# A change to a kernel

A Trainium2 kernel in raw Bass. Each change is traced through the code before it is run; then its result is given, and at the end why.

## The inputs

From the reference program:

~~~python
kernel_name = 'mk_gnn_resnorm_d1_gnn_r32_bd027d'
_drawn_inputs = setup_inputs
def setup_inputs(seed: int=0):
    np.random.seed(seed)
    _w = jnp.asarray
    def _rec_inputs():
        import jax
        import jax.numpy as jnp
        _gk = jax.random.key(seed)
        x = -0.000202 + 1 * jax.random.normal(jax.random.fold_in(_gk, 1), (50000, 128), jnp.float32)
        _s = jax.random.randint(jax.random.fold_in(_gk, 2), (12500,), 0, 50000, jnp.int32)
        _d = jax.random.randint(jax.random.fold_in(_gk, 3), (12500,), 0, 50000, jnp.int32)
        _loop = jnp.arange(50000, dtype=jnp.int32)
        src = jnp.concatenate([_s, _d, _loop])
        dst = jnp.concatenate([_d, _s, _loop])
        _o = jnp.argsort(dst, stable=True)
        src = src[_o]
        dst = dst[_o]
        return (x, src, dst)
    x, src, dst = _rec_inputs()
    def _L0_gnn_setup():
        import jax, jax.numpy as jnp
        import numpy as np
        NUM_LAYERS = 4
        HIDDEN = 128
        N_NODES = 50000
        N_EDGES = 25000
        def _gru_cell(inp, h, w_ih, w_hh, b_ih, b_hh):
            gi = inp @ w_ih.T + b_ih
            gh = h @ w_hh.T + b_hh
            i_r, i_z, i_n = jnp.split(gi, 3, axis=-1)
            h_r, h_z, h_n = jnp.split(gh, 3, axis=-1)
            r = jax.nn.sigmoid(i_r + h_r)
            z = jax.nn.sigmoid(i_z + h_z)
            n = jnp.tanh(i_n + r * h_n)
            return (1.0 - z) * n + z * h
        key = jax.random.key(seed)
        ks = jax.random.split(key, 8)
        s = 1.0 / np.sqrt(HIDDEN)
        node_embed = jax.random.normal(ks[0], (N_NODES, HIDDEN), dtype=jnp.float32)
        edge_index = jax.random.randint(ks[1], (2, N_EDGES), 0, N_NODES, dtype=jnp.int64)
        weight = jax.random.normal(ks[2], (NUM_LAYERS, HIDDEN, HIDDEN), dtype=jnp.float32) * s
        w_ih = jax.random.normal(ks[3], (3 * HIDDEN, HIDDEN), dtype=jnp.float32) * s
        w_hh = jax.random.normal(ks[4], (3 * HIDDEN, HIDDEN), dtype=jnp.float32) * s
        b_ih = jax.random.normal(ks[5], (3 * HIDDEN,), dtype=jnp.float32) * s
        b_hh = jax.random.normal(ks[6], (3 * HIDDEN,), dtype=jnp.float32) * s
        return {'node_embed': node_embed, 'edge_index': edge_index, 'weight': weight, 'w_ih': w_ih, 'w_hh': w_hh, 'b_ih': b_ih, 'b_hh': b_hh}
    _L0_gnn_all = _L0_gnn_setup()
    _L0_gnn_in = {k: v for k, v in _L0_gnn_all.items() if k in ('weight', 'w_ih', 'w_hh', 'b_ih', 'b_hh')}
    del _L0_gnn_all
    return {'x': x, 'src': src, 'dst': dst, 'L0_gnn_weight': _L0_gnn_in['weight'], 'L0_gnn_w_ih': _L0_gnn_in['w_ih'], 'L0_gnn_w_hh': _L0_gnn_in['w_hh'], 'L0_gnn_b_ih': _L0_gnn_in['b_ih'], 'L0_gnn_b_hh': _L0_gnn_in['b_hh']}
def setup_inputs(seed=0):
    import zlib
    import numpy as np
    out = dict(_drawn_inputs(seed))
    spreads = {}
    factors = {}
    for name, (base, spread) in spreads.items():
        noise = np.random.default_rng([zlib.crc32(name.encode()), seed]).standard_normal(out[name].shape)
        drawn = base * np.exp(spread * noise) if base else spread * noise
        out[name] = jnp.asarray(drawn.astype(out[name].dtype))
    for name, factor in factors.items():
        out[name] = (out[name] * factor).astype(out[name].dtype)
    return out
~~~

## The kernel

This version passes the check below. Parts that the changes do not touch are left out, as marked.

~~~python
from contextlib import ExitStack
import concourse.bass as bass
from concourse import mybir
F32 = mybir.dt.float32
F32R = mybir.dt.float32r
I32 = mybir.dt.int32
ALU = mybir.AluOpType
ACT = mybir.ActivationFunctionType
P = 128
D = 128
ROWS = 80
RPP = 5
BLK = ROWS * RPP
TILES = 2
CAP = TILES * P
RING = 5
CHUNK = 120
WCH = 7
WIN = CHUNK * WCH
EPS = 1e-5
V_DIAG = 2
V_ROWS = 10
V_BIAS = 11
V_WEIGHTS = V_BIAS + 1
V_SLOTS = V_WEIGHTS + 9 + 2 * (CAP // 8) - 1 + 3
V_TABLES = V_SLOTS + 1
V_CHECKS = V_TABLES + 3
V_FLAG = V_CHECKS + 1
def build(nc, x, src, dst, weight, w_ih, w_hh, b_ih, b_hh, out):
    N = x.shape[0]
    E = src.shape[0]
    L = weight.shape[0]
    NB = N // BLK
    GROUPS = NB // RING
    EP = NB
    EC = E // EP
    CPR = EC // CHUNK
    NCH = E // CHUNK
    assert NB * BLK == N and GROUPS * RING == NB and EP * EC == E and CPR * CHUNK == EC and NB <= P
    edge_sum = nc.dram_tensor("edge_sum", [N, D], F32, kind="Internal").ap()
    states = [x] + [nc.dram_tensor(f"state_{l}", [N, D], F32, kind="Internal").ap() for l in range(1, L)]
    def rows_of(t, b):
        v = t.rearrange("(b p k) f -> b p (k f)", p=ROWS, k=RPP)
        return v[bass.ds(b, 1), :, :].rearrange("b p m -> (b p) m")
    ctx = ExitStack()
    with ctx:
        def sb(name, shape, dt=F32):
            return ctx.enter_context(nc.sbuf_tensor(name, shape, dt))
        def ps(name, cols):
            return ctx.enter_context(nc.psum_tensor(name, [P, cols], F32))
        def sem(name):
            return ctx.enter_context(nc.semaphore(name))
# ... lines 53 to 90 left out
        before = sb("before", [CHUNK, CHUNK])
# ... lines 92 to 104 left out
        gath = sb("gath", [P, RING, TILES, D])
        g_hi = sb("g_hi", [P, RING, TILES, D], F32R)
# ... lines 107 to 125 left out
        x_rows = sb("x_rows", [ROWS, RING, RPP * D])
# ... lines 127 to 152 left out
        s_xld = [sem(f"x_rows_loaded_{u}") for u in range(RING)]
        s_gath = [sem(f"edges_gathered_{u}") for u in range(RING)]
        s_store = [sem(f"rows_stored_{u}") for u in range(RING)]
        s_pH = sem("h_transposed")
        s_hT = sem("h_copied")
        s_hhi = sem("h_high_parts")
        s_hlo = sem("h_low_parts")
        s_ghi = sem("gathered_high_parts")
        s_glo = sem("gathered_low_parts")
        s_ahi = sem("agg_high_parts")
        s_alo = sem("agg_low_parts")
        s_sel = sem("selection_built")
        s_pA = sem("edges_summed")
        s_agg = sem("agg_made")
        s_R = sem("r_product")
# ... lines 168 to 198 left out
        block = ctx.enter_context(nc.Block())
        def blocks(eng, step):
            for u in range(RING):
                step(0, u, u == 0, False)
            with eng.Fori(1, GROUPS - 1) as i:
                for u in range(RING):
                    step(i, u, False, False)
            for u in range(RING):
                step(GROUPS - 1, u, False, u == RING - 1)
        def after(i, u, k=1):
            i, u = i + (u + k) // RING, (u + k) % RING
            return RING * i + u, u, i
        def exists(i, u, k):
            return not isinstance(i, int) or RING * i + u + k < NB
        def one_by_one(eng, step):
            step(0, True)
            with eng.Fori(1, NB) as b:
                step(b, False)
        @block.sync
        def _(sp):
            sp.dma_start(dst_i[0:EP, :], dst.rearrange("(p j) -> p j", p=EP)).then_inc(s_edges, 16)
            sp.dma_start(src_i[0:EP, :], src.rearrange("(p j) -> p j", p=EP)).then_inc(s_edges, 16)
            sp.wait_ge(s_const, 1)
            sp.dma_start(nxt_i[0:EP - 1, :],
                         dst[1:1 + (EP - 1) * EC].rearrange("(p j) -> p j", j=EC)).then_inc(s_edges, 16)
            sp.dma_start(nxt_i[EP - 1:EP, 0:EC - 1],
                         dst[1 + (EP - 1) * EC:E].rearrange("(p j) -> p j", p=1)).then_inc(s_edges, 16)
            sp.dma_start(w_in[:, :, :], weight.rearrange("l i o -> i l o")).then_inc(s_w, 16)
            sp.dma_start(wih_in[:, :, :], w_ih.rearrange("(c o) k -> o c k", c=3)).then_inc(s_w, 16)
            sp.dma_start(whh_in[:, :, :], w_hh.rearrange("(c o) k -> o c k", c=3)).then_inc(s_w, 16)
            sp.dma_start(bih[:, :], b_ih.rearrange("(c o) -> o c", c=3), allow_slow_non_contiguous=True).then_inc(s_w, 16)
            sp.dma_start(bhh[:, :], b_hh.rearrange("(c o) -> o c", c=3), allow_slow_non_contiguous=True).then_inc(s_w, 16)
            def load(l, b, u):
                sp.dma_start(h_rows[:, u, :], rows_of(states[l], b)).then_inc(s_load[u], 16)
                if l == L - 1:
                    sp.dma_start(x_rows[:, u, :], rows_of(x, b)).then_inc(s_xld[u], 16)
            def store(l, b, u):
                sp.wait_ge(s_o, l * NB + b + 1)
                to = out if l == L - 1 else states[l + 1]
                sp.dma_start(rows_of(to, b), o_rows[:, u, :]).then_inc(s_store[u], 16)
            def fast_path():
                for l in range(L):
                    if l:
                        for u in range(RING):
                            sp.wait_ge(s_store[u], 16 * GROUPS * l)
                        sp.wait_ge(s_pH, l * NB)
                    for u in range(RING):
                        load(l, u, u)
                    with sp.Fori(0, GROUPS - 1) as i:
                        for u in range(RING):
                            b = RING * i + u
                            store(l, b, u)
                            load(l, b + RING, u)
                    for u in range(RING):
                        store(l, NB - RING + u, u)
                for u in range(RING):
                    sp.wait_ge(s_store[u], 16 * GROUPS * L)
            def general_path():
                for l in range(L):
                    if l:
                        sp.wait_ge(s_store[0], 16 * NB * l)
                    with sp.Fori(0, NB) as b:
                        sp.dma_start(rows_of(edge_sum, b), zeros[:, :]).then_inc(s_sum0, 16)
                    sp.wait_ge(s_sum0, 16 * NB * (l + 1))
                    def edge_row(r, first):
                        if not (first and l == 0):
                            sp.wait_ge(s_esc, 16 * (l * NCH + r))
                            sp.nop(nofuse=True)
                        for arr, to in ((src, e_src), (dst, e_dst)):
                            rows = arr.rearrange("(r j o) -> r j o", j=CHUNK, o=1)
                            sp.dma_start(to[:, :], rows[bass.ds(r, 1), :, :].rearrange("r j o -> (r j) o")).then_inc(s_eld[l], 16)
                    edge_row(0, True)
                    with sp.Fori(1, NCH) as r:
                        edge_row(r, False)
                    sp.wait_ge(s_esc, 16 * NCH * (l + 1))
                    def one(b, first):
                        if not (first and l == 0):
                            sp.wait_ge(s_store[0], 16 * (l * NB + b))
                            sp.nop(nofuse=True)
                        load(l, b, 0)
                        sp.dma_start(y_rows[:, 1, :], rows_of(edge_sum, b)).then_inc(s_agld, 16)
                        store(l, b, 0)
                    one_by_one(sp, one)
                sp.wait_ge(s_store[0], 16 * NB * L)
            sp.wait_ge(s_v, V_FLAG)
            flag = sp.value_load(flag_i[0:1, 0:1])
            with sp.If(flag == 0):
                fast_path()
            with sp.Else():
                general_path()
        @block.gpsimd
        def _(pool):
            nc.gpsimd.memset(nxt_i[:, :], N).then_inc(s_const, 1)
            nc.gpsimd.memset(ones[:, :], 1.0).then_inc(s_const, 1)
            nc.gpsimd.memset(ident[:, :], 0.0).then_inc(s_zero, 1)
            nc.gpsimd.iota(node_of_col[:, :], [[1, RPP], [RPP, ROWS]], base=0, channel_multiplier=0,
                           allow_small_or_imprecise_dtypes=True).then_inc(s_const, 1)
            nc.gpsimd.iota(blk_start[:, :], [[0, 1]], base=0, channel_multiplier=BLK,
                           allow_small_or_imprecise_dtypes=True).then_inc(s_const, 1)
            pool.wait_ge(s_zero, 1)
            nc.gpsimd.affine_select(out=ident[:, :], in_=ident[:, :], compare_op=ALU.not_equal, fill=1.0, base=0,
                                    pattern=[[-1, P]], channel_multiplier=1).then_inc(s_const, 1)
            nc.gpsimd.memset(win_dst[:, :], -1).then_inc(s_zero, 1)
            nc.gpsimd.memset(win_src[:, :], 0).then_inc(s_zero, 1)
            nc.gpsimd.memset(gath[:, :, :, :], 0.0).then_inc(s_zero, 1)
            nc.gpsimd.memset(mhalf[:, :], -0.5).then_inc(s_zero, 1)
            nc.gpsimd.memset(zeros[:, :], 0.0).then_inc(s_zero, 1)
            nc.gpsimd.memset(before[:, :], 1.0).then_inc(s_zero, 1)
            pool.wait_ge(s_zero, 7)
            nc.gpsimd.affine_select(out=before[:, :], in_=before[:, :], compare_op=ALU.is_gt, fill=0.0, base=0,
                                    pattern=[[-1, CHUNK]], channel_multiplier=1).then_inc(s_zero, 1)
            pool.wait_ge(s_v, V_ROWS)
# ... lines 311 to 317 left out
            last_node = pool.to_reg(N - 1)
            def split_h(l, b, u):
                pool.wait_ge(s_hhi, l * NB + b + 1)
                nc.gpsimd.tensor_tensor(h_lo[:, u, :], hT[:, u, :], h_hi[:, u, :].bitcast(F32),
                                        ALU.subtract).then_inc(s_hlo, 1)
            def root(l, b, u):
                pool.wait_ge(s_eps, b + 1)
                nc.gpsimd.tensor_tensor(rstd[:, u, :], veps[:, u, :], mhalf[:, :], ALU.pow).then_inc(s_rstd, 1)
            def fast_path():
                for l in range(L):
                    if l:
                        for u in range(RING):
                            pool.wait_ge(s_store[u], 16 * GROUPS * l)
                    def gather(b, u, used):
                        g = l * NB + b
                        if used:
                            pool.wait_ge(s_glo, g - RING + 1)
                            pool.nop(nofuse=True)
                        nc.gpsimd.tensor_copy(idx[:, :, u:u + 1], edge_src[:, :, bass.ds(b, 1)]).then_inc(s_idx, 1)
                        pool.wait_ge(s_idx, g + 1)
                        pool.nop(nofuse=True)
                        for j in range(TILES):
                            pool.indirect_dma_start(
                                out=gath[:, u, j, :], out_offset=None, in_=states[l],
                                in_offset=bass.IndirectOffsetOnAxis(ap=idx[:, j, u:u + 1], axis=0),
                                bounds_check=last_node, oob_is_err=False).then_inc(s_gath[u], 16)
                    def split_gathered(b, u, gathers, used):
                        g = l * NB + b
                        if used:
                            pool.wait_ge(s_pA, g - RING + 1)
                        pool.wait_ge(s_gath[u], 16 * TILES * gathers)
                        pool.nop(nofuse=True)
                        nc.gpsimd.tensor_copy(g_hi[:, u, :, :], gath[:, u, :, :]).then_inc(s_ghi, 1)
                        pool.wait_ge(s_ghi, g + 1)
                        nc.gpsimd.tensor_tensor(g_lo[:, u, :, :], gath[:, u, :, :], g_hi[:, u, :, :].bitcast(F32),
                                                ALU.subtract).then_inc(s_glo, 1)
                    def step(i, u, first, last):
                        if first:
                            for v in range(RING - 1):
                                gather(v, v, l > 0)
                            split_h(l, 0, 0)
                            split_gathered(0, 0, GROUPS * l + 1, l > 0)
                            split_h(l, 1, 1)
                        if exists(i, u, RING - 1):
                            nb, nu, ni = after(i, u, RING - 1)
                            gather(nb, nu, l > 0 or not isinstance(ni, int) or ni > 0)
                        if not last:
                            nb, nu, ni = after(i, u)
                            split_gathered(nb, nu, GROUPS * l + ni + 1, l > 0 or not isinstance(ni, int) or ni > 0)
                        if exists(i, u, 2):
                            split_h(l, *after(i, u, 2)[:2])
                        if l == L - 1:
                            if not first:
                                root(l, *after(i, u, -1)[:2])
                            if last:
                                root(l, RING * i + u, u)
                    blocks(pool, step)
            def general_path():
                for l in range(L):
                    def edge_row(r, first):
                        k = l * NCH + r
                        pool.wait_ge(s_eld[l], 2 * 16 * (r + 1))
                        pool.nop(nofuse=True)
                        for frm, at, to in ((states[l], e_src, e_rows), (edge_sum, e_dst, e_old)):
                            pool.indirect_dma_start(out=to[:, :], out_offset=None, in_=frm,
                                                    in_offset=bass.IndirectOffsetOnAxis(ap=at[:, :], axis=0),
                                                    bounds_check=last_node, oob_is_err=False).then_inc(s_ego[l], 16)
                        pool.wait_ge(s_ev, 5 * (k + 1))
                        pool.nop(nofuse=True)
                        pool.indirect_dma_start(out=edge_sum, in_=e_new[:, :], in_offset=None,
                                                out_offset=bass.IndirectOffsetOnAxis(ap=e_at[:, :], axis=0),
                                                bounds_check=last_node, oob_is_err=False).then_inc(s_esc, 16)
                    edge_row(0, True)
                    with pool.Fori(1, NCH) as r:
                        edge_row(r, False)
                    def one(b, first):
                        split_h(l, b, 0)
                        if l == L - 1:
                            root(l, b, 0)
                    one_by_one(pool, one)
            pool.wait_ge(s_v, V_FLAG)
            flag = pool.value_load(flag_i[0:1, 0:1])
            with pool.If(flag == 0):
                fast_path()
            with pool.Else():
                general_path()
        @block.tensor
        def _(pe):
# ... lines 406 to 415 left out
            for l, bank in enumerate((pZ, pHN, pIN, pH)):
                nc.tensor.matmul(bank[:, 0:3 * D], wT[:, l, :], wihT[:, :], start=True, stop=True).then_inc(s_wf, 1)
            pe.wait_ge(s_v, V_DIAG)
            for m in range(CPR):
                c = m * P
                last = nc.tensor.matmul(pO[0:NB, c:c + EP], ones[0:EP, 0:NB], diag[0:EP, m, 0:EP], start=True, stop=True)
            last.then_inc(s_bc, 1)
            pe.wait_ge(s_v, V_SLOTS)
            for j in range(TILES):
                nc.tensor.transpose(pA[:, j * NB:(j + 1) * NB], slot_dl[0:NB, j * P:(j + 1) * P], ident[0:NB, 0:NB])
            for j in range(TILES):
                last = nc.tensor.transpose(pA[:, (TILES + j) * NB:(TILES + j + 1) * NB],
                                           slot_src[0:NB, j * P:(j + 1) * P], ident[0:NB, 0:NB])
            last.then_inc(s_tab, 1)
            pe.wait_ge(s_v, V_CHECKS)
            pe.wait_ge(s_wfc, L)
            nc.tensor.matmul(pR[0:1, 0:1], checks[0:NB, :], ones[0:NB, 0:1], start=True, stop=True).then_inc(s_flag, 1)
            def at_least(s, value, start):
                if not start:
                    pe.wait_ge(s, value)
            def turn_h(l, b, u, loads, start):
                g = l * NB + b
                pe.wait_ge(s_load[u], 16 * loads)
                at_least(s_hhi, g, start)
                for k in range(RPP):
                    last = nc.tensor.transpose(pH[:, k * ROWS:(k + 1) * ROWS], h_rows[:, u, k * D:(k + 1) * D],
                                               ident[0:ROWS, 0:ROWS])
                last.then_inc(s_pH, 1)
            def sum_edges(l, b, u, start):
                g = l * NB + b
                pe.wait_ge(s_glo, g + 1)
                pe.wait_ge(s_sel, g + 1)
                at_least(s_agg, g, start)
                passes = [(part, j) for j in range(TILES) for part in (g_hi, g_lo)]
                for k, (part, j) in enumerate(passes):
                    last = nc.tensor.matmul(pA[:, 0:BLK], part[:, u, j, :], sel[:, u, j, :],
                                            start=k == 0, stop=k == len(passes) - 1)
                last.then_inc(s_pA, 1)
            def gates(l, b, u, start):
                g = l * NB + b
                pe.wait_ge(s_hlo, g + 1)
                pe.wait_ge(s_alo, g + 1)
                def product(bank, c, sides):
                    passes = []
                    for side in sides:
                        x_hi, x_lo, w_hi, w_lo = {
                            "in": (a_hi, a_lo, wf_hi[:, l, c * D:(c + 1) * D], wf_lo[:, l, c * D:(c + 1) * D]),
                            "state": (h_hi, h_lo, whh_hi[:, c * D:(c + 1) * D], whh_lo[:, c * D:(c + 1) * D])}[side]
                        passes += [(w_hi, x_hi), (w_hi, x_lo), (w_lo, x_hi)]
                    for k, (w, xx) in enumerate(passes):
                        last = nc.tensor.matmul(bank[:, 0:BLK], w, xx[:, u, :], start=k == 0, stop=k == len(passes) - 1)
                    return last
                at_least(s_r, g, start)
                product(pR, 0, ("in", "state")).then_inc(s_R, 1)
                at_least(s_t1, g, start)
                product(pHN, 2, ("state",)).then_inc(s_HN, 1)
                at_least(s_t2, g, start)
                product(pIN, 2, ("in",)).then_inc(s_IN, 1)
                at_least(s_z, g, start)
                product(pZ, 1, ("in", "state")).then_inc(s_Z, 1)
# ... lines 476 to 489 left out
            def fast_path():
                for l in range(L):
                    def step(i, u, first, last):
                        start = first and l == 0
                        if first:
                            turn_h(l, 0, 0, GROUPS * l + 1, start)
                            sum_edges(l, 0, 0, start)
                            turn_h(l, 1, 1, GROUPS * l + 1, False)
                        if exists(i, u, 2):
                            nb, nu, ni = after(i, u, 2)
                            turn_h(l, nb, nu, GROUPS * l + ni + 1, False)
                        if not last:
                            sum_edges(l, *after(i, u)[:2], False)
                        gates(l, RING * i + u, u, start)
                        if not first:
                            pb, pu, _ = after(i, u, -1)
                            turn_back(l, pb, pu, isinstance(i, int) and pb == 0)
                        if last:
                            turn_back(l, RING * i + u, u, False)
                    blocks(pe, step)
            def general_path():
                for l in range(L):
                    def edge_row(r, first):
                        k = l * NCH + r
                        pe.wait_ge(s_ediag, k + 1)
                        nc.tensor.matmul(pZ[0:CHUNK, 0:CHUNK], ones[0:CHUNK, 0:CHUNK], e_diag[:, :],
                                         start=True, stop=True).then_inc(s_ebc, 1)
                        pe.wait_ge(s_ev, 5 * k + 2)
                        pe.wait_ge(s_ego[l], 2 * 16 * (r + 1))
                        nc.tensor.matmul(pHN[0:CHUNK, 0:D], e_same[:, :], e_rows[:, :],
                                         start=True, stop=True).then_inc(s_esum, 1)
                    edge_row(0, True)
                    with pe.Fori(1, NCH) as r:
                        edge_row(r, False)
                    def one(b, first):
                        start = first and l == 0
                        turn_h(l, b, 0, l * NB + b + 1, start)
                        pe.wait_ge(s_agld, 16 * (l * NB + b + 1))
                        at_least(s_agg, l * NB + b, start)
                        for k in range(RPP):
                            last = nc.tensor.transpose(pA[:, k * ROWS:(k + 1) * ROWS], y_rows[:, 1, k * D:(k + 1) * D],
                                                       ident[0:ROWS, 0:ROWS])
                        last.then_inc(s_pA, 1)
                        gates(l, b, 0, start)
                        turn_back(l, b, 0, first)
                    one_by_one(pe, one)
            pe.wait_ge(s_v, V_FLAG)
            flag = pe.value_load(flag_i[0:1, 0:1])
            with pe.If(flag == 0):
                fast_path()
            with pe.Else():
                general_path()
        @block.scalar
        def _(act):
            act.wait_ge(s_wt, 1)
            nc.scalar.copy(wT[:, :, :].rearrange("p l d -> p (l d)"), pH[:, 0:L * D]).then_inc(s_wtc, 1)
            nc.scalar.copy(wihT[:, :], pA[:, 0:3 * D]).then_inc(s_wtc, 1)
            nc.scalar.copy(whh_hi[:, :], pR[:, 0:3 * D]).then_inc(s_wtc, 1)
            for l, bank in enumerate((pZ, pHN, pIN, pH)):
                act.wait_ge(s_wf, l + 1)
                nc.scalar.copy(wf_hi[:, l, :], bank[:, 0:3 * D]).then_inc(s_wfc, 1)
            def copy_h(l, b, u):
                act.wait_ge(s_pH, l * NB + b + 1)
                nc.scalar.copy(hT[:, u, :], pH[:, 0:BLK]).then_inc(s_hT, 1)
                nc.scalar.copy(h_hi[:, u, :], pH[:, 0:BLK]).then_inc(s_hhi, 1)
            def high_part(l, b, u):
                act.wait_ge(s_agg, l * NB + b + 1)
                nc.scalar.copy(a_hi[:, u, :], aggT[:, u, :]).then_inc(s_ahi, 1)
            def gates(l, b, u):
                g = l * NB + b
                act.wait_ge(s_R, g + 1)
                nc.scalar.activation(rg[:, :], pR[:, 0:BLK], ACT.Sigmoid, bias=bsum[:, 0:1]).then_inc(s_r, 1)
                act.wait_ge(s_t2, g + 1)
                nc.scalar.activation(ng[:, :], t2[:, :], ACT.Tanh, bias=bih[:, 2:3]).then_inc(s_n, 1)
                act.wait_ge(s_Z, g + 1)
                nc.scalar.activation(zg[:, :], pZ[:, 0:BLK], ACT.Sigmoid, bias=bsum[:, 1:2]).then_inc(s_z, 1)
            def rows_out(l, b, u, stored):
                g = l * NB + b
                if stored is not None:
                    act.wait_ge(s_store[u], 16 * stored)
                if l < L - 1:
                    act.wait_ge(s_pO, g + 1)
                    nc.scalar.copy(o_rows[:, u, :], pO[0:ROWS, 0:RPP * D]).then_inc(s_o, 1)
                else:
                    act.wait_ge(s_nmr, b + 1)
                    for k in range(RPP):
                        last = nc.scalar.activation(o_rows[:, u, k * D:(k + 1) * D], y_rows[:, u, k * D:(k + 1) * D],
                                                    ACT.Identity, bias=nmr[:, u, k:k + 1], scale=rstd[:, u, k:k + 1])
                    last.then_inc(s_o, 1)
            def fast_path():
                for l in range(L):
                    def earlier(i):
                        return None if l == 0 and isinstance(i, int) and i == 0 else GROUPS * l + i
                    def step(i, u, first, last):
                        if first:
                            copy_h(l, 0, 0)
                            high_part(l, 0, 0)
                            copy_h(l, 1, 1)
                        if exists(i, u, 2):
                            copy_h(l, *after(i, u, 2)[:2])
                        if not last:
                            high_part(l, *after(i, u)[:2])
                        gates(l, RING * i + u, u)
                        if not first:
                            pb, pu, pi = after(i, u, -1)
                            rows_out(l, pb, pu, earlier(pi))
                        if last:
                            rows_out(l, RING * i + u, u, earlier(i))
                    blocks(act, step)
            def general_path():
                for l in range(L):
                    def one(b, first):
                        copy_h(l, b, 0)
                        high_part(l, b, 0)
                        gates(l, b, 0)
                        rows_out(l, b, 0, None if first and l == 0 else l * NB + b)
                    one_by_one(act, one)
            act.wait_ge(s_v, V_FLAG)
            flag = act.value_load(flag_i[0:1, 0:1])
            with act.If(flag == 0):
                fast_path()
            with act.Else():
                general_path()
        @block.vector
        def _(dve):
            steps = [0]
            def done(ins):
                steps[0] += 1
                ins.then_inc(s_v, 1)
                dve.wait_ge(s_v, steps[0])
# ... lines 620 to 691 left out
            assert steps[0] == V_FLAG
            def select(b, u, j):
                ins = v.tensor_scalar(sel[:, u, j, :], node_of_col[:, :], edge_dl[:, j, bass.ds(b, 1)], None, ALU.is_equal)
                if j == TILES - 1:
                    ins.then_inc(s_sel, 1)
            def low_part(l, b, u):
                dve.wait_ge(s_ahi, l * NB + b + 1)
                v.tensor_tensor(a_lo[:, u, :], aggT[:, u, :], a_hi[:, u, :].bitcast(F32), ALU.subtract).then_inc(s_alo, 1)
            def aggregate(l, b, u):
                g = l * NB + b
                dve.wait_ge(s_hT, g + 1)
                dve.wait_ge(s_pA, g + 1)
                v.tensor_tensor(aggT[:, u, :], pA[:, 0:BLK], hT[:, u, :], ALU.add).then_inc(s_agg, 1)
            def n_argument(l, b, u, start):
                g = l * NB + b
                if not start:
                    dve.wait_ge(s_new, g)
                dve.wait_ge(s_HN, g + 1)
                dve.wait_ge(s_r, g + 1)
                v.scalar_tensor_tensor(t1[:, :], pHN[:, 0:BLK], bhh[:, 2:3], rg[:, :],
                                       ALU.add, ALU.mult).then_inc(s_t1, 1)
                dve.wait_ge(s_IN, g + 1)
                dve.wait_ge(s_t1, g + 1)
                v.tensor_tensor(t2[:, :], pIN[:, 0:BLK], t1[:, :], ALU.add).then_inc(s_t2, 1)
            def mix(l, b, u):
                g = l * NB + b
                dve.wait_ge(s_n, g + 1)
                v.tensor_tensor(t1[:, :], hT[:, u, :], ng[:, :], ALU.subtract).then_inc(s_d, 1)
                dve.wait_ge(s_z, g + 1)
                dve.wait_ge(s_d, g + 1)
                v.tensor_tensor(t2[:, :], zg[:, :], t1[:, :], ALU.mult).then_inc(s_e, 1)
                dve.wait_ge(s_e, g + 1)
                v.tensor_tensor(newT[:, u, :], t2[:, :], ng[:, :], ALU.add).then_inc(s_new, 1)
            def normalise(l, b, u, loads):
                dve.wait_ge(s_pO, l * NB + b + 1)
                dve.wait_ge(s_xld[u], 16 * loads)
                v.scalar_tensor_tensor(y_rows[:, u, :], x_rows[:, u, :], 2.0, pO[0:ROWS, 0:RPP * D],
                                       ALU.mult, ALU.add).then_inc(s_y, 1)
                dve.wait_ge(s_y, b + 1)
                for k in range(RPP):
                    last = v.bn_stats(bn[:, u, k, :], y_rows[:, u, k * D:(k + 1) * D])
                last.then_inc(s_bn, 1)
                dve.wait_ge(s_bn, b + 1)
                v.tensor_tensor(mv[:, u, :, 0], bn[:, u, :, 1], bn[:, u, :, 4], ALU.add)
                v.scalar_tensor_tensor(mv[:, u, :, 1], bn[:, u, :, 2], D * EPS, bn[:, u, :, 5], ALU.add, ALU.add)
                v.tensor_tensor(mv[:, u, :, 2], bn[:, u, :, 1], bn[:, u, :, 4], ALU.subtract).then_inc(s_mv, 1)
                dve.wait_ge(s_mv, 2 * b + 1)
                v.scalar_tensor_tensor(mv[:, u, :, 3], mv[:, u, :, 2], 0.25, mv[:, u, :, 2],
                                       ALU.mult, ALU.mult).then_inc(s_mv, 1)
                dve.wait_ge(s_mv, 2 * b + 2)
                v.scalar_tensor_tensor(veps[:, u, :], mv[:, u, :, 1], 1.0 / D, mv[:, u, :, 3],
                                       ALU.mult, ALU.add).then_inc(s_eps, 1)
                dve.wait_ge(s_rstd, b + 1)
                v.scalar_tensor_tensor(nmr[:, u, :], mv[:, u, :, 0], -0.5, rstd[:, u, :],
                                       ALU.mult, ALU.mult).then_inc(s_nmr, 1)
            def fast_path():
                for l in range(L):
                    def step(i, u, first, last):
                        if first:
                            for j in range(TILES):
                                select(0, 0, j)
                            aggregate(l, 0, 0)
                            for j in range(TILES):
                                select(1, 1, j)
                            low_part(l, 0, 0)
                        if not last:
                            aggregate(l, *after(i, u)[:2])
                        if exists(i, u, 2):
                            select(*after(i, u, 2)[:2], 0)
                        if not last:
                            low_part(l, *after(i, u)[:2])
                        n_argument(l, RING * i + u, u, first and l == 0)
                        if exists(i, u, 2):
                            select(*after(i, u, 2)[:2], 1)
                        mix(l, RING * i + u, u)
                        if l == L - 1:
                            if not first:
                                pb, pu, pi = after(i, u, -1)
                                normalise(l, pb, pu, pi + 1)
                            if last:
                                normalise(l, RING * i + u, u, i + 1)
                    blocks(dve, step)
            def general_path():
                dve.wait_ge(s_zero, 8)
                for l in range(L):
                    def edge_row(r, first):
                        k = l * NCH + r
                        dve.wait_ge(s_eld[l], 2 * 16 * (r + 1))
                        v.tensor_copy(e_dstf[:, :], e_dst[:, :]).then_inc(s_ev, 1)
                        dve.wait_ge(s_ev, 5 * k + 1)
                        v.tensor_scalar(e_diag[:, :], ident[0:CHUNK, 0:CHUNK], e_dstf[:, :], None,
                                        ALU.mult).then_inc(s_ediag, 1)
                        dve.wait_ge(s_ebc, k + 1)
                        v.tensor_scalar(e_same[:, :], pZ[0:CHUNK, 0:CHUNK], e_dstf[:, :], None,
                                        ALU.is_equal).then_inc(s_ev, 1)
                        dve.wait_ge(s_ev, 5 * k + 2)
                        v.scalar_tensor_tensor(e_junk[:, :], e_same[:, :], 1.0, before[:, :], ALU.mult, ALU.mult,
                                               accum_out=e_dup[:, :]).then_inc(s_ev, 1)
                        dve.wait_ge(s_ev, 5 * k + 3)
                        v.scalar_tensor_tensor(e_at[:, :], e_dup[:, :], 65536.0, e_dstf[:, :],
                                               ALU.mult, ALU.add).then_inc(s_ev, 1)
                        dve.wait_ge(s_esum, k + 1)
                        v.tensor_tensor(e_new[:, :], pHN[0:CHUNK, 0:D], e_old[:, :], ALU.add).then_inc(s_ev, 1)
                    edge_row(0, True)
                    with dve.Fori(1, NCH) as r:
                        edge_row(r, False)
                    def one(b, first):
                        dve.wait_ge(s_pA, l * NB + b + 1)
                        v.tensor_copy(aggT[:, 0, :], pA[:, 0:BLK]).then_inc(s_agg, 1)
                        low_part(l, b, 0)
                        n_argument(l, b, 0, first and l == 0)
                        mix(l, b, 0)
                        if l == L - 1:
                            normalise(l, b, 0, b + 1)
                    one_by_one(dve, one)
            flag = dve.value_load(flag_i[0:1, 0:1])
            with dve.If(flag == 0):
                fast_path()
            with dve.Else():
                general_path()
_INS = ['x', 'src', 'dst', 'L0_gnn_weight', 'L0_gnn_w_ih', 'L0_gnn_w_hh', 'L0_gnn_b_ih', 'L0_gnn_b_hh']
_OUTS = [((50000, 128), 'float32')]
def kernel(**inputs):
    import numpy as _np
    import concourse.bacc as _bacc
    from concourse import mybir as _mybir
    from concourse.bass_utils import run_bass_kernel_spmd as _run
    nc = _bacc.Bacc("TRN2", target_bir_lowering=False, num_devices=1)
    arrays, args = {}, []
    for name in _INS:
        a = _np.ascontiguousarray(inputs[name])
        arrays[f"in_{name}_dram"] = a
        args.append(nc.dram_tensor(f"in_{name}_dram", a.shape, _mybir.dt.from_np(a.dtype), kind="ExternalInput").ap())
    for i, (shape, dtype) in enumerate(_OUTS):
        dt = _mybir.dt.from_np(_np.dtype(dtype))
        args.append(nc.dram_tensor(f"out_{i}_dram", shape, dt, kind="ExternalOutput").ap())
    build(nc, *args)
    r = _run(nc, [arrays], core_ids=[0])
    got = tuple(r.results[0][f"out_{i}_dram"] for i in range(len(_OUTS)))
    return got[0]
~~~

## The check

Each version is built for the chip and then run in the instruction-level simulator with its race detector on. The run must end, and the outputs must be finite and agree with the reference within bounds. A version can fail by a data race, a semaphore race, a deadlock, NaN or inf, wrong values, a read of memory that it has not written, or a refusal by the build. The simulator fills memory that was never written with NaN and refuses most reads of bytes that still belong to an earlier tile.

## Change 1, to the kernel above

~~~diff
--- before.py
+++ after.py
@@ -18,6 +18,7 @@
 WCH = 7
 WIN = CHUNK * WCH
 EPS = 1e-5
+NLAG = 3
 V_DIAG = 2
 V_ROWS = 10
 V_BIAS = 11
@@ -210,6 +211,8 @@
             return RING * i + u, u, i
         def exists(i, u, k):
             return not isinstance(i, int) or RING * i + u + k < NB
+        def exists_before(i, u, k):
+            return not isinstance(i, int) or RING * i + u >= k
         def one_by_one(eng, step):
             step(0, True)
             with eng.Fori(1, NB) as b:
@@ -230,8 +233,8 @@
             sp.dma_start(bhh[:, :], b_hh.rearrange("(c o) -> o c", c=3), allow_slow_non_contiguous=True).then_inc(s_w, 16)
             def load(l, b, u):
                 sp.dma_start(h_rows[:, u, :], rows_of(states[l], b)).then_inc(s_load[u], 16)
-                if l == L - 1:
-                    sp.dma_start(x_rows[:, u, :], rows_of(x, b)).then_inc(s_xld[u], 16)
+            def load_x(b, u):
+                sp.dma_start(x_rows[:, u, :], rows_of(x, b)).then_inc(s_xld[u], 16)
             def store(l, b, u):
                 sp.wait_ge(s_o, l * NB + b + 1)
                 to = out if l == L - 1 else states[l + 1]
@@ -244,13 +247,26 @@
                         sp.wait_ge(s_pH, l * NB)
                     for u in range(RING):
                         load(l, u, u)
-                    with sp.Fori(0, GROUPS - 1) as i:
+                    if l == L - 1:
                         for u in range(RING):
-                            b = RING * i + u
-                            store(l, b, u)
-                            load(l, b + RING, u)
-                    for u in range(RING):
-                        store(l, NB - RING + u, u)
+                            load_x(u, u)
+                    def step(i, u, first, last):
+                        if l < L - 1:
+                            store(l, RING * i + u, u)
+                        elif exists_before(i, u, NLAG):
+                            pb, pu, _ = after(i, u, -NLAG)
+                            store(l, pb, pu)
+                            if exists(i, u, RING - NLAG):
+                                load_x(pb + RING, pu)
+                        else:
+                            sp.wait_ge(s_pH, l * NB + RING * i + u + 1)
+                        if exists(i, u, RING):
+                            load(l, RING * i + u + RING, u)
+                    blocks(sp, step)
+                    if l == L - 1:
+                        for k in range(NLAG, 0, -1):
+                            pb, pu, _ = after(GROUPS, 0, -k)
+                            store(l, pb, pu)
                 for u in range(RING):
                     sp.wait_ge(s_store[u], 16 * GROUPS * L)
             def general_path():
@@ -276,6 +292,8 @@
                             sp.wait_ge(s_store[0], 16 * (l * NB + b))
                             sp.nop(nofuse=True)
                         load(l, b, 0)
+                        if l == L - 1:
+                            load_x(b, 0)
                         sp.dma_start(y_rows[:, 1, :], rows_of(edge_sum, b)).then_inc(s_agld, 16)
                         store(l, b, 0)
                     one_by_one(sp, one)
@@ -341,37 +359,29 @@
                                 out=gath[:, u, j, :], out_offset=None, in_=states[l],
                                 in_offset=bass.IndirectOffsetOnAxis(ap=idx[:, j, u:u + 1], axis=0),
                                 bounds_check=last_node, oob_is_err=False).then_inc(s_gath[u], 16)
-                    def split_gathered(b, u, gathers, used):
-                        g = l * NB + b
-                        if used:
-                            pool.wait_ge(s_pA, g - RING + 1)
-                        pool.wait_ge(s_gath[u], 16 * TILES * gathers)
-                        pool.nop(nofuse=True)
-                        nc.gpsimd.tensor_copy(g_hi[:, u, :, :], gath[:, u, :, :]).then_inc(s_ghi, 1)
-                        pool.wait_ge(s_ghi, g + 1)
+                    def split_gathered(b, u):
+                        pool.wait_ge(s_ghi, l * NB + b + 1)
                         nc.gpsimd.tensor_tensor(g_lo[:, u, :, :], gath[:, u, :, :], g_hi[:, u, :, :].bitcast(F32),
                                                 ALU.subtract).then_inc(s_glo, 1)
                     def step(i, u, first, last):
                         if first:
                             for v in range(RING - 1):
                                 gather(v, v, l > 0)
-                            split_h(l, 0, 0)
-                            split_gathered(0, 0, GROUPS * l + 1, l > 0)
-                            split_h(l, 1, 1)
+                            for v in range(2):
+                                split_h(l, v, v)
+                                split_gathered(v, v)
                         if exists(i, u, RING - 1):
                             nb, nu, ni = after(i, u, RING - 1)
                             gather(nb, nu, l > 0 or not isinstance(ni, int) or ni > 0)
-                        if not last:
-                            nb, nu, ni = after(i, u)
-                            split_gathered(nb, nu, GROUPS * l + ni + 1, l > 0 or not isinstance(ni, int) or ni > 0)
                         if exists(i, u, 2):
                             split_h(l, *after(i, u, 2)[:2])
-                        if l == L - 1:
-                            if not first:
-                                root(l, *after(i, u, -1)[:2])
-                            if last:
-                                root(l, RING * i + u, u)
+                            split_gathered(*after(i, u, 2)[:2])
+                        if l == L - 1 and exists_before(i, u, NLAG):
+                            root(l, *after(i, u, -NLAG)[:2])
                     blocks(pool, step)
+                    if l == L - 1:
+                        for k in range(NLAG, 0, -1):
+                            root(l, *after(GROUPS, 0, -k)[:2])
             def general_path():
                 for l in range(L):
                     def edge_row(r, first):
@@ -552,6 +562,10 @@
                 act.wait_ge(s_pH, l * NB + b + 1)
                 nc.scalar.copy(hT[:, u, :], pH[:, 0:BLK]).then_inc(s_hT, 1)
                 nc.scalar.copy(h_hi[:, u, :], pH[:, 0:BLK]).then_inc(s_hhi, 1)
+            def high_gathered(l, b, u, gathers):
+                act.wait_ge(s_gath[u], 16 * TILES * gathers)
+                nc.scalar.copy(g_hi[:, u, :, :].rearrange("p j d -> p (j d)"),
+                               gath[:, u, :, :].rearrange("p j d -> p (j d)")).then_inc(s_ghi, 1)
             def high_part(l, b, u):
                 act.wait_ge(s_agg, l * NB + b + 1)
                 nc.scalar.copy(a_hi[:, u, :], aggT[:, u, :]).then_inc(s_ahi, 1)
@@ -578,24 +592,31 @@
                     last.then_inc(s_o, 1)
             def fast_path():
                 for l in range(L):
+                    lag = NLAG if l == L - 1 else 1
                     def earlier(i):
                         return None if l == 0 and isinstance(i, int) and i == 0 else GROUPS * l + i
                     def step(i, u, first, last):
                         if first:
                             copy_h(l, 0, 0)
+                            high_gathered(l, 0, 0, GROUPS * l + 1)
                             high_part(l, 0, 0)
                             copy_h(l, 1, 1)
+                            high_gathered(l, 1, 1, GROUPS * l + 1)
                         if exists(i, u, 2):
                             copy_h(l, *after(i, u, 2)[:2])
                         if not last:
                             high_part(l, *after(i, u)[:2])
                         gates(l, RING * i + u, u)
-                        if not first:
-                            pb, pu, pi = after(i, u, -1)
+                        if exists_before(i, u, lag):
+                            pb, pu, pi = after(i, u, -lag)
                             rows_out(l, pb, pu, earlier(pi))
-                        if last:
-                            rows_out(l, RING * i + u, u, earlier(i))
+                        if exists(i, u, 2):
+                            nb, nu, ni = after(i, u, 2)
+                            high_gathered(l, nb, nu, GROUPS * l + ni + 1)
                     blocks(act, step)
+                    for k in range(lag, 0, -1):
+                        pb, pu, pi = after(GROUPS, 0, -k)
+                        rows_out(l, pb, pu, earlier(pi))
             def general_path():
                 for l in range(L):
                     def one(b, first):
@@ -741,6 +762,7 @@
                 dve.wait_ge(s_mv, 2 * b + 2)
                 v.scalar_tensor_tensor(veps[:, u, :], mv[:, u, :, 1], 1.0 / D, mv[:, u, :, 3],
                                        ALU.mult, ALU.add).then_inc(s_eps, 1)
+            def shift(b, u):
                 dve.wait_ge(s_rstd, b + 1)
                 v.scalar_tensor_tensor(nmr[:, u, :], mv[:, u, :, 0], -0.5, rstd[:, u, :],
                                        ALU.mult, ALU.mult).then_inc(s_nmr, 1)
@@ -756,21 +778,29 @@
                             low_part(l, 0, 0)
                         if not last:
                             aggregate(l, *after(i, u)[:2])
-                        if exists(i, u, 2):
-                            select(*after(i, u, 2)[:2], 0)
+                        if not first:
+                            mix(l, *after(i, u, -1)[:2])
                         if not last:
                             low_part(l, *after(i, u)[:2])
                         n_argument(l, RING * i + u, u, first and l == 0)
                         if exists(i, u, 2):
-                            select(*after(i, u, 2)[:2], 1)
-                        mix(l, RING * i + u, u)
+                            for j in range(TILES):
+                                select(*after(i, u, 2)[:2], j)
+                        if last:
+                            mix(l, RING * i + u, u)
                         if l == L - 1:
-                            if not first:
-                                pb, pu, pi = after(i, u, -1)
+                            if exists_before(i, u, NLAG):
+                                shift(*after(i, u, -NLAG)[:2])
+                            if exists_before(i, u, NLAG - 1):
+                                pb, pu, pi = after(i, u, 1 - NLAG)
                                 normalise(l, pb, pu, pi + 1)
-                            if last:
-                                normalise(l, RING * i + u, u, i + 1)
                     blocks(dve, step)
+                    if l == L - 1:
+                        for k in range(NLAG, 0, -1):
+                            if k < NLAG:
+                                pb, pu, pi = after(GROUPS, 0, -k)
+                                normalise(l, pb, pu, pi + 1)
+                            shift(*after(GROUPS, 0, -k)[:2])
             def general_path():
                 dve.wait_ge(s_zero, 8)
                 for l in range(L):
@@ -803,6 +833,7 @@
                         mix(l, b, 0)
                         if l == L - 1:
                             normalise(l, b, 0, b + 1)
+                            shift(b, 0)
                     one_by_one(dve, one)
             flag = dve.value_load(flag_i[0:1, 0:1])
             with dve.If(flag == 0):
~~~

### Trace

1. The hunks in order.
 - `NLAG = 3` and `exists_before` are new.
 - SP: `load_x` is split from `load`; the fast path steps through `blocks`, delaying last-layer stores by 3 (`s_o`, `s_pH`, `x_rows`, `h_rows`).
 - SP general path: calls `load_x`.
 - Pool: `split_gathered` loses the `g_hi` copy and its `s_pA` and `s_gath` waits, and runs for block b+2; `root` moves to block b-3, with an epilogue.
 - Act: new `high_gathered` writes `g_hi` and increments `s_ghi`; last-layer `rows_out` lags by 3.
 - DVE: `shift` is cut out of `normalise`; `mix` moves to block b-1; `select` is joined; `normalise` runs for b-2 and `shift` for b-3; the general path gets `shift`.

2. Numbers. N = 50000 and BLK = 400 give NB = 125 and GROUPS = 25, with L = 4. `after(GROUPS, 0, -3)` gives i = 25 + (-3)//5 = 24, u = 2, block 122; k = 2 and 1 give 123 and 124. `exists_before(0, u, 3)` is false for u = 0, 1, 2 and true from u = 3. The epilogues therefore cover 122 to 124 and the loops 0 to 121.

3. SP. In the last layer step 0 waits `s_pH >= 376`, so `load` of block 5 cannot overwrite `h_rows` slot 0 before its transpose. From step 3, `store(b-3)` waits `s_o`, which Act raises after `copy_h(b+2)`, itself behind `s_pH` for b+2. Slot b is free by then. `load_x` of block b+2 reuses the slot that `normalise(b-3)` read, and the same `s_o` follows that read. Earlier layers keep the old order of store then load. These counts are consistent.

4. Does `high_gathered` overwrite `g_hi` while TensorE reads it? It writes the slot of block b-3 at step b. Earlier in that step `high_part(b+1)` waited `s_agg >= g+2`, and `aggregate` raises that only after `s_pA >= g+2`. The sums of b-3 are over. At a layer start, slots 0 and 1 belong to blocks 120 and 121, and Act has already waited for `s_agg` of block 124. Pool's `g_lo` write follows `s_ghi`, so it inherits this order. The removed `s_pA` wait is replaced by that chain.

5. Is `gath` protected? `gather` waits `s_glo >= g-RING+1`; `g_lo` comes after `s_ghi`, hence after Act's read as well. `high_gathered` waits `16 * TILES * gathers` on the slot's own semaphore: 32 for block 0, the full count. Operands: Act reads SBUF fp32 and writes SBUF fp32r, as `copy_h` does into `h_hi`, and the rearranged rows are contiguous 256-element runs. This closes.

6. Moved `mix`. DVE step b does `aggregate(b+1)`, `mix(b-1)`, `low_part(b+1)`, `n_argument(b)`. The wait `s_new >= g` in `n_argument(b)` is met by `mix(b-1)` just before. `ng` and `zg` of block b are written after `s_t2 >= g+1`, so after `mix(b-1)` read the old values. `hT` slot b-3 is rewritten by `copy_h(b+2)` after Act saw `s_t2 >= b`, which follows `mix(b-2)`. No hazard shows.

7. Layers 0 to 2, can the engines advance? Pool step b waits `s_ghi` for b+2, raised at the end of Act step b. Before it Act passes `gates(b)` and `rows_out(b-1)`, which waits `s_pO` from `turn_back(b-1)`. TensorE reaches that after `sum_edges(b+1)`, needing `s_glo` for b+1, supplied by Pool step b-1 (or by the `first` part). No circle closes on the printed lines; the inside of `turn_back` is left out.

8. Last layer, l = 3, offset 375. Does `root` still come early enough for `shift` and `rows_out`? The order within each engine's step b is as follows.
 - Act: `copy_h(b+2)`, `high_part(b+1)`, `gates(b)`, `rows_out(b-3)`, then `high_gathered(b+2)`.
 - Pool: `gather(b+4)`, `split_h(b+2)`, `split_gathered(b+2)`, then `root(b-3)`.
 - DVE: the gate work, `shift(b-3)`, then `normalise(b-2)`.

9. Run by hand. Act's `first` part splits blocks 0 and 1; steps 0, 1, 2 split 2, 3, 4 with no `rows_out`, since `exists_before` is false. `s_ghi` stands at 375 + 5 = 380. Pool's steps 0 to 2 handle up to block 4 and run no `root`. DVE step 2 runs `normalise(0)`, so `s_eps` reaches 1.

10. Step 3, b = 3:
 - Act, after `gates(3)`, meets `rows_out(0)`: `act.wait_ge(s_nmr, b + 1)`, so `s_nmr >= 1`.
 - `s_nmr` is incremented only in `shift`. DVE step 3 reaches `shift(0)`: `dve.wait_ge(s_rstd, b + 1)`, so `s_rstd >= 1`.
 - `s_rstd` is incremented only in `root`. Pool's first `root(0)` stands at the end of Pool step 3, behind `split_gathered(5)`: `pool.wait_ge(s_ghi, l * NB + b + 1)`, so 375 + 6 = 381.
 - The 381st `s_ghi` increment in this path is Act's `high_gathered(5)` in step 3, placed after `rows_out(0)`.

11. Could any engine slip past? A wait holds the instructions behind it on the same engine's queue; the Trainium skill's PSUM page calls the ScalarE, VectorE and GpSimd queues strict FIFO. Act cannot issue `high_gathered(5)` before `rows_out(0)`, nor Pool `root(0)` before the wait for 381. `high_gathered(5)` has no other call: `first` makes only 0 and 1, and step u makes u+2. The epilogue roots cover 122 to 124 only. The circle is Act on DVE, DVE on Pool, Pool on Act, independent of timing.

12. Does this path run? It is the `flag == 0` branch. The flag computation lies in left-out lines, but random edges average 25000/125 = 200 non-loop edges per block against CAP = 256, which suits the fast path. In the general path `root`, `normalise` and `shift` keep a workable order.

13. Weighing. The slot reuse traced on printed lines is ordered, operands are legal, and layers 0 to 2 advance. In layer 3, block 3, three engines wait on one another on every schedule, with nothing outside to release them. The expected failure is a hang before any last-layer row is stored.

Verdict before the run: it deadlocks (chance of passing: 3 in 100).

### Result

The version deadlocked.

~~~text
DeadlockException: Deadlock detected!
simulate(): machine quiescent with 30 timeline(s) still parked — deadlock:
  core 0 I-1705: parked on SemWait { wait: SyncWait { sync_type: semaphore, id: 135, ant_name: Some("gathered_high_parts"), wait_mode: sem_ge_imm, wait_value: Some(381), wait_reg: None }, receive_overhead_ns: 35 }
  core 0 I-4448: parked on SemWait { wait: SyncWait { sync_type: semaphore, id: 156, ant_name: Some("residual_added"), wait_mode: sem_ge_imm, wait_value: Some(2), wait_reg: None }, receive_overhead_ns: 29 }
  core 0 I-458: parked on SemWait { wait: SyncWait { sync_type: semaphore, id: 155, ant_name: Some("rows_ready"), wait_mode: sem_ge_imm, wait_value: Some(376), wait_reg: None }, receive_overhead_ns: 0 }
  core 0 I-6442: parked on SemWait { wait: SyncWait { sync_type: semaphore, id: 161, ant_name: Some("shift_made"), wait_mode: sem_ge_imm, wait_value: Some(1), wait_reg: None }, receive_overhead_ns: 8 }
[cut]
~~~

## Trying a fix

Step 10 found this circle: 381 is Pool's `split_gathered(5)`, `shift_made` 1 Act's `rows_out(0)`, `rows_ready` 376 SP's store; the DVE line is likely `normalise(1)`, queued behind `shift(0)`. The message is cut. Act must issue `high_gathered(b+2)` before `rows_out(b-3)`, which keeps splits ahead of stores.

~~~diff
--- before.py
+++ after.py
@@ -608,10 +608,10 @@
                             high_part(l, *after(i, u)[:2])
                         gates(l, RING * i + u, u)
+                        if exists(i, u, 2):
+                            nb, nu, ni = after(i, u, 2)
+                            high_gathered(l, nb, nu, GROUPS * l + ni + 1)
                         if exists_before(i, u, lag):
                             pb, pu, pi = after(i, u, -lag)
                             rows_out(l, pb, pu, earlier(pi))
-                        if exists(i, u, 2):
-                            nb, nu, ni = after(i, u, 2)
-                            high_gathered(l, nb, nu, GROUPS * l + ni + 1)
                     blocks(act, step)
                     for k in range(lag, 0, -1):
~~~

After `gates(3)`, `high_gathered(5)` needs only a gather that Pool issued in step 1. It raises `s_ghi` to 381, so `root(0)`, `shift(0)` and `rows_out(0)` follow in turn. The `g_hi` slot stays safe, because `high_part(b+1)` still precedes the write. Counts and space are unchanged. The remaining risk is a second fault in the last layer, above all in `turn_back`, whose waits on `pO` are left out; the printed order suggests that it is small. Chance of passing: 86 in 100.

The patched version passed the check.

The run confirms that the new Act order removes the hang; the patched version was not run on a chip. The patch cures the fault and keeps the longer lag and Act's share of the splitting; it gives up only `rows_out` ahead of the split in each Act step. "Act must issue" is too strong: Pool could run `root` before `split_gathered`. That the `residual_added` line is DVE's is doubtful: the wait on `s_rstd` in `shift(0)`, which the cut message does not show, holds DVE ahead of `normalise(1)`, so that line is likelier TensorE's, in the left-out `turn_back`.

## Why change 1 failed

The rule is that the increment a wait needs must not stand, on its own in-order engine, behind a wait that depends on the first one. It comes from the order of the code plus the Trainium skill's PSUM page. Before the change Pool made `g_hi` itself, so the increment that its wait on `s_ghi` needed came from its own earlier copy and did not stand behind Act's `rows_out`.

A chip would hang too: the skill's debugging page lists unsatisfiable semaphore waits as a cause of hangs.

The trace in hindsight. Steps 9 to 11 decided it, and they hold. Step 2's ranges fit a lag of 3, not `normalise`, whose loops reach block 122 and whose epilogue covers 123 and 124, nor Act's `rows_out` in layers 0 to 2, where the lag is 1 and the epilogue covers 124 alone. Step 5's comparison is wrong on the source: `copy_h` reads `pH`, a PSUM tensor, not SBUF. Step 6's `s_t2 >= b` should read `s_t2 >= g`, since the count carries the layer's offset. Step 12 guessed that the fast path runs, since the flag lines are left out; the parked wait on `s_ghi`, which only the fast path contains, settles it. Step 7 left `turn_back` open; reaching that wait shows that layers 0 to 2 advanced, and the patched version's pass shows that no second hang lay behind the first in the last layer. Step 13's forecast that no last-layer row is stored agrees with SP parked on its first store there. The trace left out that TensorE likely parks as well.

To carry over. When work in a software pipeline is delayed, reordered or moved between in-order engines, write each engine's order for the first step where the delayed work starts, for a steady step and for the last steps, and check that no wait needs an increment that stands behind a wait depending on that same wait.
